# Rescheduling of the scan pass: earlier layernorm, scan and post steps, post-norm software-pipelined over five steps on the vector engine, and a two-part start-up layernorm

A Trainium2 kernel in raw Bass, reviewed for correctness before it was run.

## The reference

~~~python
import numpy as np
import jax
import jax.numpy as jnp
def _softmax(x, axis=-1):
    return jax.nn.softmax(x, axis=axis)
def _gelu(x):
    return jax.nn.gelu(x, approximate=True)
def _silu(x):
    return jax.nn.silu(x)
def _sigmoid(x):
    return jax.nn.sigmoid(x)
def _layernorm(x, axis=-1, eps=1e-05):
    m = jnp.mean(x, axis=axis, keepdims=True)
    v = jnp.var(x, axis=axis, keepdims=True)
    return (x - m) / jnp.sqrt(v + eps)
def _scatter_add(tgt, idx, src, axis=0):
    return tgt.at[idx].add(src)
def _segment_sum(src, seg, n):
    return jax.ops.segment_sum(src, seg, n)
kernel_name = 'mk_macaron_d1_jaxref_r4_948a5a'
def setup_inputs(seed: int=0):
    np.random.seed(seed)
    _w = jnp.asarray
    def _L0_attn_setup():
        import jax, jax.numpy as jnp
        import numpy as np
        B, T, D, K = (4, 512, 512, 4)
        LN_EPS = 1e-05
        def _gated_scan(lam, z):
            b, t, d = z.shape
            k = lam.shape[0]
            a = jnp.broadcast_to(lam.astype(z.dtype), (b, t, d, k))
            zb = jnp.broadcast_to(z[..., None], (b, t, d, k))
            def combine(c1, c2):
                a1, b1 = c1
                a2, b2 = c2
                return (a1 * a2, b2 + a2 * b1)
            _, m = jax.lax.associative_scan(combine, (a, zb), axis=1)
            return m
        key = jax.random.key(seed)
        k_x, k_w = jax.random.split(key, 2)
        x = jax.random.normal(k_x, (B, T, D), dtype=jnp.float32)
        W = jax.random.normal(k_w, (D, D), dtype=jnp.float32) / np.sqrt(D)
        lam0 = jnp.asarray([0.999, 0.99, 0.9, 0.999], dtype=jnp.float32)
        lam_logit = jnp.log(lam0 / (1.0 - lam0))
        eta = jnp.asarray([1.0, 1.0, 1.0, 0.1], dtype=jnp.float32)
        gamma = jnp.ones((D,), dtype=jnp.float32)
        beta = jnp.zeros((D,), dtype=jnp.float32)
        return {'x': x, 'W': W, 'lam_logit': lam_logit, 'eta': eta, 'gamma': gamma, 'beta': beta}
    _L0_attn_in = _L0_attn_setup()
    def _L0_ffn_setup():
        import jax, jax.numpy as jnp
        import numpy as np
        DIM_IN = 512
        DIM_HIDDEN = 2048
        key = jax.random.key(seed)
        k_x, k_g, k_u, k_d = jax.random.split(key, 4)
        s_in = 1.0 / np.sqrt(DIM_IN)
        s_hid = 1.0 / np.sqrt(DIM_HIDDEN)
        x = jax.random.normal(k_x, (4, 512, DIM_IN), dtype=jnp.float32)
        w_gate = jax.random.uniform(k_g, (DIM_HIDDEN, DIM_IN), jnp.float32, -s_in, s_in)
        w_up = jax.random.uniform(k_u, (DIM_HIDDEN, DIM_IN), jnp.float32, -s_in, s_in)
        w_down = jax.random.uniform(k_d, (DIM_IN, DIM_HIDDEN), jnp.float32, -s_hid, s_hid)
        return {'x': x, 'w_gate': w_gate, 'w_up': w_up, 'w_down': w_down}
    _L0_ffn_in = _L0_ffn_setup()
    _d = {'L0_attn_x': _L0_attn_in['x'], 'L0_attn_W': _L0_attn_in['W'], 'L0_attn_lam_logit': _L0_attn_in['lam_logit'], 'L0_attn_eta': _L0_attn_in['eta'], 'L0_attn_gamma': _L0_attn_in['gamma'], 'L0_attn_beta': _L0_attn_in['beta'], 'L0_ffn_w_gate': _L0_ffn_in['w_gate'], 'L0_ffn_w_up': _L0_ffn_in['w_up'], 'L0_ffn_w_down': _L0_ffn_in['w_down']}
    _x0 = _d['L0_attn_x']
    _d['L0_attn_x'] = jax.random.normal(jax.random.fold_in(jax.random.key(seed), 1), (4, 512, 512), dtype=_x0.dtype)
    del _x0
    return _d
def reference(L0_attn_x, L0_attn_W, L0_attn_lam_logit, L0_attn_eta, L0_attn_gamma, L0_attn_beta, L0_ffn_w_gate, L0_ffn_w_up, L0_ffn_w_down):
    def _L0_attn_ref(x, W, lam_logit, eta, gamma, beta):
        import jax, jax.numpy as jnp
        import numpy as np
        B, T, D, K = (4, 512, 512, 4)
        LN_EPS = 1e-05
        def _gated_scan(lam, z):
            b, t, d = z.shape
            k = lam.shape[0]
            a = jnp.broadcast_to(lam.astype(z.dtype), (b, t, d, k))
            zb = jnp.broadcast_to(z[..., None], (b, t, d, k))
            def combine(c1, c2):
                a1, b1 = c1
                a2, b2 = c2
                return (a1 * a2, b2 + a2 * b1)
            _, m = jax.lax.associative_scan(combine, (a, zb), axis=1)
            return m
        lam = jax.nn.sigmoid(lam_logit)
        z = jnp.einsum('btd,ed->bte', x, W)
        m = _gated_scan(lam, z)
        h = z + jnp.einsum('btdk,k->btd', m, eta)
        mu = jnp.mean(h, axis=-1, keepdims=True)
        var = jnp.mean(jnp.square(h - mu), axis=-1, keepdims=True)
        return gamma * (h - mu) * jax.lax.rsqrt(var + LN_EPS) + beta
    def _L0_ffn_ref(x, w_gate, w_up, w_down):
        import jax, jax.numpy as jnp
        import numpy as np
        DIM_IN = 512
        DIM_HIDDEN = 2048
        gate = jnp.einsum('bsd,hd->bsh', x, w_gate)
        up = jnp.einsum('bsd,hd->bsh', x, w_up)
        gated = jax.nn.silu(gate) * up
        return jnp.einsum('bsh,dh->bsd', gated, w_down)
    x = L0_attn_x
    x = x + 0.5 * _L0_ffn_ref(_layernorm(x, axis=-1), L0_ffn_w_gate, L0_ffn_w_up, L0_ffn_w_down)
    x = x + _L0_attn_ref(_layernorm(x, axis=-1), L0_attn_W, L0_attn_lam_logit, L0_attn_eta, L0_attn_gamma, L0_attn_beta)
    x = x + 0.5 * _L0_ffn_ref(_layernorm(x, axis=-1), L0_ffn_w_gate, L0_ffn_w_up, L0_ffn_w_down)
    return x
_drawn_inputs = setup_inputs
def setup_inputs(seed=0):
    import zlib
    import numpy as np
    out = dict(_drawn_inputs(seed))
    spreads = {'L0_attn_gamma': (1.0, 0.2), 'L0_attn_beta': (0.0, 0.1)}
    factors = {}
    for name, (base, spread) in spreads.items():
        noise = np.random.default_rng([zlib.crc32(name.encode()), seed]).standard_normal(out[name].shape)
        drawn = base * np.exp(spread * noise) if base else spread * noise
        out[name] = jnp.asarray(drawn.astype(out[name].dtype))
    for name, factor in factors.items():
        out[name] = (out[name] * factor).astype(out[name].dtype)
    return out
~~~

## The kernel before

This version passed the check below.

~~~python
from collections import namedtuple
from contextlib import ExitStack
import concourse.bass as bass
from concourse import mybir
F32 = mybir.dt.float32
F32R = mybir.dt.float32r
ALU = mybir.AluOpType
ACT = mybir.ActivationFunctionType
P = 128
EPS = 1e-5
Step = namedtuple("Step", "p odd t tp beside s sp tile f0 f done last")
def macaron_kernel(nc, x_in, w_ffn_in, w_scan_in, lam_logit_in, eta_in, gamma_in, beta_in, out):
    tiles, tokens, D = x_in.shape
    H = w_ffn_in.shape[0] * P
    K = lam_logit_in.shape[0]
    DT = D // P
    ST = tokens // P
    HT = H // P
    GU = 2 * DT * P
    LAST = HT - 1
    passes = 2 * tiles
    PRE, SCAN, POST = 2, 6, 11
    WARM = 24
    SQ = 32
    assert tokens == 512 and D == 512 and DT == ST == 4 and HT == 16 and tiles == 4 and K == 4
    with ExitStack() as ctx:
        def sb(name, shape, dt=F32):
            return ctx.enter_context(nc.sbuf_tensor(name, shape, dt))
        def sem(name):
            return ctx.enter_context(nc.semaphore(name))
        w_ffn = sb("w_ffn", [P, HT, GU + D])
        w_scan = sb("w_scan", [P, DT * P])
        w_scan_hi = sb("w_scan_hi", [P, DT * P], F32R)
        w_scan_lo = sb("w_scan_lo", [P, DT * P], F32R)
        gu_hi = sb("gu_hi", [P, 2, GU], F32R)
        gu_lo = sb("gu_lo", [P, 2, GU], F32R)
        dn_hi = sb("dn_hi", [P, 2, D], F32R)
        dn_lo = sb("dn_lo", [P, 2, D], F32R)
        xt_hi = sb("xt_hi", [P, 2, DT, tokens], F32R)
        xt_lo = sb("xt_lo", [P, 2, DT, tokens], F32R)
        hid = sb("hid", [P, 2, tokens])
        hid_hi = sb("hid_hi", [P, 2, tokens], F32R)
        hid_lo = sb("hid_lo", [P, 2, tokens], F32R)
        x_tok = sb("x_tok", [P, tiles * ST, D])
        rows = sb("rows", [P, 2, D])
        row_t = sb("row_t", [P, DT, P])
        scan_sum = sb("scan_sum", [P, DT, tokens])
        gamma = sb("gamma", [P, D])
        beta = sb("beta", [P, D])
        ident = sb("ident", [P, P])
        lam = sb("lam", [P, K])
        lam_tmp = sb("lam_tmp", [P, 2, K])
        eta = sb("eta", [P, K])
        minus_half = sb("minus_half", [P, ST])
        ln_stats = sb("ln_stats", [P, ST, 6])
        ln_mv = sb("ln_mv", [P, ST, 2])
        ln_ve = sb("ln_ve", [P, ST])
        ln_rstd = sb("ln_rstd", [P, ST])
        post_stats = sb("post_stats", [P, 6])
        post_mv = sb("post_mv", [P, 2])
        post_ve = sb("post_ve", [P, 1])
        post_rstd = sb("post_rstd", [P, 1])
        def bank(name):
            return ctx.enter_context(nc.psum_tensor(name, [P, 512], F32))
        gate_ps = bank("gate_ps")
        up_ps = bank("up_ps")
        down_ps = [bank(f"down_ps{q}") for q in range(ST)]
        aux_ps = [bank(f"aux_ps{q}") for q in range(2)]
        def by_tile(ps):
            return ps[:, :].rearrange("p (c n) -> p c n", c=DT)
        w_arrived = [sem(f"w_arrived{t}") for t in range(HT)]
        gate0_arrived = sem("gate0_arrived")
        gate0_hi_ready = sem("gate0_hi_ready")
        gate0_lo_ready = sem("gate0_lo_ready")
        last_down_done = sem("last_down_done")
        x0_arrived = [sem(f"x0_arrived{s}") for s in range(ST)]
        x_arrived = [sem(f"x_arrived{b}") for b in range(tiles)]
        lam_arrived = sem("lam_arrived")
        rows_arrived = sem("rows_arrived")
        w_scan_arrived = sem("w_scan_arrived")
        stored = sem("stored")
        ident_zero = sem("ident_zero")
        ident_ready = sem("ident_ready")
        exp_done = sem("exp_done")
        lam_steps = sem("lam_steps")
        gu_hi_ready = sem("gu_hi_ready")
        gu_lo_ready = sem("gu_lo_ready")
        dn_hi_ready = sem("dn_hi_ready")
        dn_lo_ready = sem("dn_lo_ready")
        gate_done = sem("gate_done")
        up_done = sem("up_done")
        down_done = sem("down_done")
        silu_done = sem("silu_done")
        hid_done = sem("hid_done")
        hid_hi_ready = sem("hid_hi_ready")
        hid_lo_ready = sem("hid_lo_ready")
        y_added = sem("y_added")
        ln_mv_done = sem("ln_mv_done")
        ln_ve_done = sem("ln_ve_done")
        ln_rstd_done = sem("ln_rstd_done")
        row_ready = sem("row_ready")
        turned = sem("turned")
        xt_hi_ready = sem("xt_hi_ready")
        xt_lo_ready = sem("xt_lo_ready")
        w_scan_hi_ready = sem("w_scan_hi_ready")
        w_scan_lo_ready = sem("w_scan_lo_ready")
        z_done = sem("z_done")
        z_bank_free = sem("z_bank_free")
        scan_steps = sem("scan_steps")
        scan_sum_ready = sem("scan_sum_ready")
        turned_back = sem("turned_back")
        post_mv_done = sem("post_mv_done")
        post_ve_done = sem("post_ve_done")
        post_rstd_done = sem("post_rstd_done")
        post_steps = sem("post_steps")
        def wait(eng, semaphore, n):
            if isinstance(n, int) and n <= 0:
                return
            eng.wait_ge(semaphore, n)
        def ln_count(f):
            return f - ST + 2
        def walk(eng, step, unroll_first=False, unroll_post=False):
            def run(t, count, beside, p, odd, tile, f, done, last=False, unroll=False):
                def pair(t, s, tp, n):
                    for u in range(n):
                        step(Step(p, odd, t + u, (tp + u) % 2, beside, s + u, u % 2, tile, f,
                                  f + s + u, done, last))
                if count <= 2 or unroll:
                    for s in range(0, count, 2):
                        pair(t + s, s, t % 2, min(2, count - s))
                else:
                    with eng.Fori(0, count // 2) as k:
                        pair(2 * k + t, 2 * k, t % 2, 2)
            def one_pass(p, odd, kind, tile, f, done, final=False):
                plain = dict(p=p, odd=odd, tile=tile, f=f, done=done)
                first = dict(plain, unroll=unroll_first and isinstance(p, int) and p == 0)
                if kind == "scan":
                    run(0, PRE, "", **first)
                    run(PRE, ST, "pre", **plain)
                    run(SCAN, DT, "scan", **plain)
                    run(SCAN + DT, POST - SCAN - DT, "", **plain)
                    run(POST, ST, "post", p, odd, tile, f + ST, done, unroll=unroll_post)
                    run(LAST, 1, "", last=final, **plain)
                else:
                    run(0, PRE, "", **first)
                    if kind == "ln":
                        run(PRE, ST, "ln", **first)
                        run(PRE + ST, LAST - 1 - PRE - ST, "", **first)
                    else:
                        run(PRE, LAST - 1 - PRE, "", **first)
                    run(LAST - 1, 1, "", **plain)
                    run(LAST, 1, "", last=final, **plain)
            one_pass(0, 0, "ln", 1, ST, None)
            one_pass(1, 1, "scan", 0, 2 * ST, 0)
            with eng.Fori(1, tiles - 1) as i:
                one_pass(2 * i, 0, "ln", i + 1, 12 * i + 4, i)
                one_pass(2 * i + 1, 1, "scan", i, 12 * i + 8, i - 1)
            one_pass(passes - 2, 0, "scan", tiles - 1, 12 * (tiles - 1) + 4, tiles - 1)
            one_pass(passes - 1, 1, "", None, 12 * tiles, tiles - 2, final=True)
        block = ctx.enter_context(nc.Block())
        @block.sync
        def _(sp):
            x_v = x_in.rearrange("b (s p) d -> b p s d", p=P)
            out_v = out.rearrange("b (s p) d -> b p s d", p=P)
            def load_w(t):
                sp.dma_start(w_ffn[:, t, :], w_ffn_in[t]).then_inc(w_arrived[t], 16)
            def load_x(b):
                sp.dma_start(x_tok[:, b * ST:(b + 1) * ST, :], x_v[b]).then_inc(x_arrived[b], 16)
            def load_w_scan(tile, j):
                wait(sp, w_scan_lo_ready, tile * DT + j)
                sp.dma_start(w_scan[:, :], w_scan_in[j]).then_inc(w_scan_arrived, 16)
            def store(b, p):
                sp.wait_ge(y_added, (p + 1) * ST)
                sp.dma_start(out_v[b], x_tok[:, bass.ds(b * ST, ST), :]).then_inc(stored, 16)
            for s in range(ST):
                sp.dma_start(x_tok[:, s, :], x_v[0, :, s, :]).then_inc(x0_arrived[s], 16)
            sp.dma_start(w_ffn[:, 0, 0:DT * P], w_ffn_in[0, :, 0:DT * P]).then_inc(gate0_arrived, 16)
            sp.dma_start(w_ffn[:, 0, DT * P:GU + D], w_ffn_in[0, :, DT * P:GU + D]).then_inc(w_arrived[0], 16)
            load_w(1)
            load_w(2)
            load_x(1)
            for t in range(3, HT):
                load_w(t)
            for row, row_in, n in ((eta, eta_in, K), (gamma, gamma_in, D), (beta, beta_in, D)):
                sp.dma_start(row[:, :], row_in.rearrange("(o d) -> o d", o=1).to_broadcast([P, n])
                             ).then_inc(rows_arrived, 16)
            for b in range(2, tiles):
                load_x(b)
            for j in range(DT):
                load_w_scan(0, j)
            with sp.Fori(1, tiles - 1) as i:
                store(i - 1, 2 * i)
                with sp.Fori(0, DT) as j:
                    load_w_scan(i, j)
            for j in range(DT):
                load_w_scan(tiles - 1, j)
            store(tiles - 2, passes - 2)
            for q in range(ST):
                sp.wait_ge(y_added, (passes - 1) * ST + q + 1)
                sp.dma_start(out_v[tiles - 1, :, q, :], x_tok[:, (tiles - 1) * ST + q, :]).then_inc(stored, 16)
            sp.wait_ge(stored, 16 * (tiles - 1 + ST))
        @block.scalar
        def _(act):
            def split_gu(p, t, slot, g):
                if isinstance(p, int) and p == 0:
                    act.wait_ge(w_arrived[t], 16)
                wait(act, up_done, g - 1)
                act.copy(gu_hi[:, slot, :], w_ffn[:, t, 0:GU]).then_inc(gu_hi_ready, 1)
            def split_xt(f, slot, s, xt):
                act.wait_ge(turned, f + 1)
                act.copy(xt_hi[:, slot, :, bass.ds(s * P, P)], xt).then_inc(xt_hi_ready, 1)
            def step(c):
                g = c.p * HT + c.t
                if not c.last:
                    last = isinstance(c.t, int) and c.t == LAST
                    if last:
                        split_gu(c.p + 1, 0, (c.tp + 1) % 2, g + 1)
                    else:
                        split_gu(c.p, c.t + 1, (c.tp + 1) % 2, g + 1)
                wait(act, down_done, g - 1)
                act.copy(dn_hi[:, c.tp, :], w_ffn[:, c.t, GU:GU + D]).then_inc(dn_hi_ready, 1)
                act.wait_ge(gate_done, g + 1)
                wait(act, hid_lo_ready, g - 1)
                act.activation(hid[:, c.tp, :], gate_ps[:, :], ACT.Silu).then_inc(silu_done, 1)
                if c.beside == "scan":
                    act.wait_ge(w_scan_arrived, (c.tile * DT + c.s) * 16 + 16)
                    act.copy(w_scan_hi[:, :], w_scan[:, :]).then_inc(w_scan_hi_ready, 1)
                act.wait_ge(hid_done, g + 1)
                wait(act, down_done, g - 1)
                act.copy(hid_hi[:, c.tp, :], hid[:, c.tp, :]).then_inc(hid_hi_ready, 1)
                if c.beside in ("ln", "pre", "post"):
                    split_xt(c.f, 1 - c.odd, c.s, row_t[:, :, :] if c.beside != "post" else by_tile(aux_ps[1]))
            act.dma_start(lam_tmp[:, 0, :], lam_logit_in.rearrange("(o k) -> o k", o=1).to_broadcast([P, K])
                          ).then_inc(lam_arrived, 16)
            act.wait_ge(lam_arrived, 16)
            act.activation(lam_tmp[:, 1, :], lam_tmp[:, 0, :], ACT.Exp, scale=-1.0).then_inc(exp_done, 1)
            act.wait_ge(gate0_arrived, 16)
            act.copy(gu_hi[:, 0, 0:DT * P], w_ffn[:, 0, 0:DT * P]).then_inc(gate0_hi_ready, 1)
            for s in range(ST):
                split_xt(s, 0, s, by_tile(down_ps[s]))
            act.wait_ge(w_arrived[0], 16)
            act.copy(gu_hi[:, 0, DT * P:GU], w_ffn[:, 0, DT * P:GU]).then_inc(gu_hi_ready, 1)
            walk(act, step, unroll_first=True)
        @block.gpsimd
        def _(pool):
            def ln(f, u):
                pool.wait_ge(ln_ve_done, ln_count(f))
                pool.tensor_tensor(ln_rstd[:, u:u + 1], ln_ve[:, u:u + 1], minus_half[:, 0:1], ALU.pow
                                   ).then_inc(ln_rstd_done, 1)
            def post_norm(n):
                pool.wait_ge(post_ve_done, n + 1)
                pool.tensor_tensor(post_rstd[:, :], post_ve[:, :], minus_half[:, 0:1], ALU.pow
                                   ).then_inc(post_rstd_done, 1)
            def split_gu(t, slot, g):
                pool.wait_ge(gu_hi_ready, g + 1)
                pool.tensor_tensor(gu_lo[:, slot, :], w_ffn[:, t, 0:GU], gu_hi[:, slot, :].bitcast(F32),
                                   ALU.subtract).then_inc(gu_lo_ready, 1)
            def step(c):
                g = c.p * HT + c.t
                if c.beside in ("ln", "pre"):
                    ln(c.f, c.sp)
                if c.beside == "post":
                    post_norm(c.tile * ST + c.s)
                if not c.last:
                    last = isinstance(c.t, int) and c.t == LAST
                    split_gu(0 if last else c.t + 1, (c.tp + 1) % 2, g + 1)
                if c.beside == "post":
                    ln(c.f, c.sp)
                pool.wait_ge(dn_hi_ready, g + 1)
                pool.tensor_tensor(dn_lo[:, c.tp, :], w_ffn[:, c.t, GU:GU + D], dn_hi[:, c.tp, :].bitcast(F32),
                                   ALU.subtract).then_inc(dn_lo_ready, 1)
                if c.beside == "scan":
                    pool.wait_ge(w_scan_hi_ready, c.tile * DT + c.s + 1)
                    pool.tensor_tensor(w_scan_lo[:, :], w_scan[:, :], w_scan_hi[:, :].bitcast(F32),
                                       ALU.subtract).then_inc(w_scan_lo_ready, 1)
            pool.memset(ident[:, :], 0.0).then_inc(ident_zero, 1)
            pool.memset(minus_half[:, :], -0.5).then_inc(ident_zero, 1)
            pool.wait_ge(ident_zero, 2)
            pool.affine_select(out=ident[:, :], in_=ident[:, :], compare_op=ALU.not_equal, fill=1.0, base=0,
                               pattern=[[-1, P]], channel_multiplier=1).then_inc(ident_ready, 1)
            pool.wait_ge(ln_ve_done, 1)
            pool.tensor_tensor(ln_rstd[:, :], ln_ve[:, :], minus_half[:, :], ALU.pow
                               ).then_inc(ln_rstd_done, 1)
            pool.wait_ge(gate0_hi_ready, 1)
            pool.tensor_tensor(gu_lo[:, 0, 0:DT * P], w_ffn[:, 0, 0:DT * P], gu_hi[:, 0, 0:DT * P].bitcast(F32),
                               ALU.subtract).then_inc(gate0_lo_ready, 1)
            pool.wait_ge(gu_hi_ready, 1)
            pool.tensor_tensor(gu_lo[:, 0, DT * P:GU], w_ffn[:, 0, DT * P:GU],
                               gu_hi[:, 0, DT * P:GU].bitcast(F32), ALU.subtract).then_inc(gu_lo_ready, 1)
            walk(pool, step)
        @block.vector
        def _(dve):
            def stats(f, u, x):
                dve.bn_stats(ln_stats[:, u, :], x)
                dve.drain()
                dve.bn_aggr(ln_mv[:, u, :], ln_stats[:, u, :]).then_inc(ln_mv_done, 1)
                dve.wait_ge(ln_mv_done, f + 1)
                dve.tensor_scalar(ln_ve[:, u:u + 1], ln_mv[:, u, 1:2], EPS, None, ALU.add).then_inc(ln_ve_done, 1)
            def norm(f, u, x, row):
                dve.wait_ge(ln_rstd_done, ln_count(f))
                dve.tensor_scalar(row, x, ln_mv[:, u, 0:1], ln_rstd[:, u:u + 1], ALU.subtract,
                                  ALU.mult).then_inc(row_ready, 1)
            def turn(f):
                dve.wait_ge(row_ready, f + 1)
                dve.transpose(rows[:, 1, :], rows[:, 0, :])
                blocks = rows[:, 1, :].rearrange("p (c n) -> p c n", c=DT)
                dve.drain()
                dve.wait_ge(xt_hi_ready, f)
                for tok in range(0, P, SQ):
                    for feat in range(0, P, SQ):
                        last = dve.tensor_copy(row_t[feat:feat + SQ, :, tok:tok + SQ],
                                               blocks[tok:tok + SQ, :, feat:feat + SQ])
                last.then_inc(turned, 1)
            def split_xt(f, slot, s, xt):
                dve.wait_ge(xt_hi_ready, f + 1)
                dst = bass.ds(s * P, P)
                dve.tensor_tensor(xt_lo[:, slot, :, dst], xt,
                                  xt_hi[:, slot, :, dst].bitcast(F32), ALU.subtract).then_inc(xt_lo_ready, 1)
            def scan(c):
                n = c.tile * DT + c.s
                z = aux_ps[c.sp][:, :]
                total = scan_sum[:, c.s, :]
                def m(k):
                    return dve.tensor_tensor_scan(rows[:, k % 2, :], lam[:, k:k + 1].to_broadcast([P, tokens]),
                                                  z, 0.0, ALU.mult, ALU.add)
                def add(k, to):
                    return dve.scalar_tensor_tensor(total, rows[:, k % 2, :], eta[:, k:k + 1], to, ALU.mult,
                                                    ALU.add)
                dve.wait_ge(rows_arrived, 48)
                dve.drain()
                dve.wait_ge(z_done, n + 1)
                m(0).then_inc(scan_steps, 1)
                m(1).then_inc(scan_steps, 1)
                dve.wait_ge(scan_steps, n * 6 + 1)
                add(0, z).then_inc(scan_steps, 1)
                dve.wait_ge(scan_steps, n * 6 + 3)
                m(2).then_inc(scan_steps, 1)
                add(1, total).then_inc(scan_steps, 1)
                dve.wait_ge(scan_steps, n * 6 + 5)
                m(3).then_inc(z_bank_free, 1)
                add(2, total).then_inc(scan_steps, 1)
                dve.wait_ge(z_bank_free, n + 3)
                dve.wait_ge(scan_steps, n * 6 + 6)
                add(3, total).then_inc(scan_sum_ready, 1)
            def post(c):
                n = c.tile * ST + c.s
                x = x_tok[:, c.tile * ST + c.s, :]
                dve.wait_ge(turned_back, n + 1)
                dve.bn_stats(post_stats[:, :], aux_ps[0][:, :])
                dve.drain()
                dve.bn_aggr(post_mv[:, :], post_stats[:, :]).then_inc(post_mv_done, 1)
                dve.wait_ge(post_mv_done, n + 1)
                dve.tensor_scalar(post_ve[:, :], post_mv[:, 1:2], EPS, None, ALU.add).then_inc(post_ve_done, 1)
                dve.wait_ge(turned, c.f - 1)
                dve.scalar_tensor_tensor(rows[:, c.sp, :], aux_ps[0][:, :], post_mv[:, 0:1], gamma[:, :],
                                         ALU.subtract, ALU.mult).then_inc(post_steps, 1)
                dve.wait_ge(post_steps, n * 3 + 1)
                dve.wait_ge(post_rstd_done, n + 1)
                dve.scalar_tensor_tensor(rows[:, c.sp, :], rows[:, c.sp, :], post_rstd[:, 0:1], beta[:, :],
                                         ALU.mult, ALU.add).then_inc(post_steps, 1)
                dve.wait_ge(post_steps, n * 3 + 2)
                dve.tensor_tensor(x, x, rows[:, c.sp, :], ALU.add).then_inc(post_steps, 1)
            def add_y(p, b):
                dve.wait_ge(down_done, (p + 1) * HT)
                for q in range(ST):
                    x = x_tok[:, b * ST + q, :]
                    dve.scalar_tensor_tensor(x, down_ps[q][:, :], 0.5, x, ALU.mult, ALU.add).then_inc(y_added, 1)
            def step(c):
                g = c.p * HT + c.t
                if c.beside == "ln":
                    for b in (1,) if isinstance(c.p, int) and c.p == 0 else range(2, tiles):
                        dve.wait_ge(x_arrived[b], 16)
                if c.beside == "post":
                    post(c)
                if c.beside in ("pre", "post"):
                    dve.drain()
                if c.beside in ("ln", "pre", "post"):
                    x = x_tok[:, c.tile * ST + c.s, :]
                    stats(c.f, c.sp, x)
                    if c.beside == "post":
                        dve.wait_ge(turned, c.f - 1)
                        norm(c.f, c.sp, x, rows[:, c.sp, :])
                    else:
                        dve.wait_ge(turned, c.f)
                        norm(c.f, c.sp, x, rows[:, 0, :])
                        turn(c.f)
                dve.wait_ge(silu_done, g + 1)
                dve.wait_ge(up_done, g + 1)
                dve.tensor_tensor(hid[:, c.tp, :], hid[:, c.tp, :], up_ps[:, :], ALU.mult).then_inc(hid_done, 1)
                dve.wait_ge(hid_hi_ready, g + 1)
                wait(dve, down_done, g - 1)
                dve.tensor_tensor(hid_lo[:, c.tp, :], hid[:, c.tp, :], hid_hi[:, c.tp, :].bitcast(F32),
                                  ALU.subtract).then_inc(hid_lo_ready, 1)
                if isinstance(c.t, int) and c.t == 0 and c.done is not None:
                    add_y(c.p - 1, c.done)
                if c.beside in ("ln", "pre", "post"):
                    split_xt(c.f, 1 - c.odd, c.s, row_t[:, :, :] if c.beside != "post" else by_tile(aux_ps[1]))
                if c.beside == "scan":
                    scan(c)
            dve.memset(post_mv[:, :], 0.0).then_inc(z_bank_free, 1)
            dve.memset(post_ve[:, :], 0.0).then_inc(z_bank_free, 1)
            for s in range(ST):
                dve.wait_ge(x0_arrived[s], 16)
                dve.bn_stats(ln_stats[:, s, :], x_tok[:, s, :])
            dve.drain()
            for s in range(ST):
                dve.bn_aggr(ln_mv[:, s, :], ln_stats[:, s, :]).then_inc(ln_mv_done, 1)
            dve.wait_ge(ln_mv_done, ST)
            dve.tensor_scalar(ln_ve[:, :], ln_mv[:, :, 1], EPS, None, ALU.add).then_inc(ln_ve_done, 1)
            dve.wait_ge(ln_rstd_done, 1)
            for s in range(ST):
                dve.tensor_scalar(scan_sum[:, s, :], x_tok[:, s, :], ln_mv[:, s, 0:1], ln_rstd[:, s:s + 1],
                                  ALU.subtract, ALU.mult).then_inc(row_ready, 1)
            for s in range(ST):
                split_xt(s, 0, s, by_tile(down_ps[s]))
            dve.wait_ge(exp_done, 1)
            dve.tensor_scalar(lam_tmp[:, 0, :], lam_tmp[:, 1, :], 1.0, None, ALU.add).then_inc(lam_steps, 1)
            dve.wait_ge(lam_steps, 1)
            dve.reciprocal(lam[:, :], lam_tmp[:, 0, :]).then_inc(lam_steps, 1)
            dve.wait_ge(lam_steps, 2)
            walk(dve, step)
            for q in range(ST):
                x = x_tok[:, (tiles - 1) * ST + q, :]
                dve.wait_ge(last_down_done, q + 1)
                dve.scalar_tensor_tensor(x, down_ps[q][:, :], 0.5, x, ALU.mult, ALU.add).then_inc(y_added, 1)
        @block.tensor
        def _(pe):
            def three(dst, a_hi, a_lo, b_hi, b_lo, start, stop):
                pe.matmul(dst, a_hi, b_hi, start=start, stop=False)
                pe.matmul(dst, a_hi, b_lo, start=False, stop=False)
                return pe.matmul(dst, a_lo, b_hi, start=False, stop=stop)
            def turn(f, row, ps):
                pe.wait_ge(row_ready, f + 1)
                for c in range(DT):
                    last = pe.transpose(ps[:, c * P:(c + 1) * P], row[:, c * P:(c + 1) * P], ident[:, :])
                last.then_inc(turned, 1)
            def down(slot, g, start, stop, final=False):
                pe.wait_ge(hid_lo_ready, g + 1)
                pe.wait_ge(dn_lo_ready, g + 1)
                for q in range(ST):
                    a = slice(q * P, (q + 1) * P)
                    last = three(down_ps[q][:, :], hid_hi[:, slot, a], hid_lo[:, slot, a], dn_hi[:, slot, :],
                                 dn_lo[:, slot, :], start, stop)
                    if final:
                        last.then_inc(last_down_done, 1)
                if not final:
                    last.then_inc(down_done, 1)
            def step(c):
                g = c.p * HT + c.t
                at = c.t if isinstance(c.t, int) else None
                if c.beside == "post":
                    pe.wait_ge(scan_sum_ready, (c.tile + 1) * DT)
                    wait(pe, post_steps, (c.tile * ST + c.s) * 3)
                    for e in range(DT):
                        last = pe.transpose(aux_ps[0][:, e * P:(e + 1) * P],
                                            scan_sum[:, e, c.s * P:(c.s + 1) * P], ident[:, :])
                    last.then_inc(turned_back, 1)
                if at == 0:
                    pe.wait_ge(xt_hi_ready, c.f0)
                for base, dst, free, done in ((0, gate_ps, silu_done, gate_done),
                                              (DT * P, up_ps, hid_done, up_done)):
                    if at == 0 and isinstance(c.p, int) and c.p == 0 and dst is gate_ps:
                        pe.wait_ge(gate0_lo_ready, 1)
                    else:
                        pe.wait_ge(gu_lo_ready, g + 1)
                    wait(pe, free, g)
                    w = [slice(base + k * P, base + (k + 1) * P) for k in range(DT)]
                    if at == 0 and dst is gate_ps:
                        for k in range(DT):
                            pe.matmul(dst[:, :], gu_hi[:, c.tp, w[k]], xt_hi[:, c.odd, k, :], start=k == 0,
                                      stop=False)
                            pe.matmul(dst[:, :], gu_lo[:, c.tp, w[k]], xt_hi[:, c.odd, k, :], start=False,
                                      stop=False)
                        pe.wait_ge(xt_lo_ready, c.f0)
                        for k in range(DT):
                            last = pe.matmul(dst[:, :], gu_hi[:, c.tp, w[k]], xt_lo[:, c.odd, k, :],
                                             start=False, stop=k == DT - 1)
                    else:
                        for k in range(DT):
                            last = three(dst[:, :], gu_hi[:, c.tp, w[k]], gu_lo[:, c.tp, w[k]],
                                         xt_hi[:, c.odd, k, :], xt_lo[:, c.odd, k, :], k == 0, k == DT - 1)
                    last.then_inc(done, 1)
                if at == 0:
                    if c.done is not None:
                        down((c.tp + 1) % 2, g - 1, False, True)
                else:
                    if at == 1:
                        wait(pe, y_added, c.p * ST)
                    down((c.tp + 1) % 2, g - 1, at == 1, False)
                if c.beside == "post":
                    pe.wait_ge(xt_lo_ready, c.f)
                    turn(c.f, rows[:, c.sp, :], aux_ps[1])
                if c.beside == "scan":
                    unit = c.tile * DT + c.s
                    if c.sp == 0:
                        pe.wait_ge(xt_lo_ready, c.f0 + ST)
                    pe.wait_ge(w_scan_lo_ready, unit + 1)
                    pe.wait_ge(z_bank_free, unit + 1)
                    for k in range(DT):
                        a = slice(k * P, (k + 1) * P)
                        last = three(aux_ps[c.sp][:, :], w_scan_hi[:, a], w_scan_lo[:, a],
                                     xt_hi[:, 1 - c.odd, k, :], xt_lo[:, 1 - c.odd, k, :], k == 0, k == DT - 1)
                    last.then_inc(z_done, 1)
            pe.wait_ge(ident_ready, 1)
            for _ in range(WARM):
                pe.matmul(gate_ps[:, 0:P], ident[:, :], ident[:, :], start=True, stop=True)
            for f in range(ST):
                turn(f, scan_sum[:, f, :], down_ps[f])
            walk(pe, step, unroll_post=True)
            down(LAST % 2, passes * HT - 1, False, True, final=True)
def kernel(**inputs):
    import numpy as np
    import concourse.bacc as bacc
    from concourse.bass_utils import run_bass_kernel_spmd
    def tiles_of(w):
        r, f = w.shape
        return w.reshape(r // P, P, f // P, P).transpose(0, 3, 2, 1)
    x = np.ascontiguousarray(inputs["L0_attn_x"])
    gate = tiles_of(np.asarray(inputs["L0_ffn_w_gate"]))
    up = tiles_of(np.asarray(inputs["L0_ffn_w_up"]))
    down = np.asarray(inputs["L0_ffn_w_down"])
    n = gate.shape[0]
    w_ffn = np.concatenate([gate.reshape(n, P, -1), up.reshape(n, P, -1), down.T.reshape(n, P, -1)], axis=2)
    w_scan = tiles_of(np.asarray(inputs["L0_attn_W"]))
    arrays = {
        "x_in": x,
        "w_ffn_in": np.ascontiguousarray(w_ffn),
        "w_scan_in": np.ascontiguousarray(w_scan.reshape(w_scan.shape[0], P, -1)),
        "lam_logit_in": np.ascontiguousarray(inputs["L0_attn_lam_logit"]),
        "eta_in": np.ascontiguousarray(inputs["L0_attn_eta"]),
        "gamma_in": np.ascontiguousarray(inputs["L0_attn_gamma"]),
        "beta_in": np.ascontiguousarray(inputs["L0_attn_beta"]),
    }
    nc = bacc.Bacc("TRN2", target_bir_lowering=False, num_devices=1, dynamic_dma_scratch_size=1024)
    args = [nc.dram_tensor(name, a.shape, F32, kind="ExternalInput").ap() for name, a in arrays.items()]
    out = nc.dram_tensor("out", x.shape, F32, kind="ExternalOutput").ap()
    macaron_kernel(nc, *args, out)
    r = run_bass_kernel_spmd(nc, [arrays], core_ids=[0])
    return r.results[0]["out"]
~~~

## The change

The change shortens the critical path of the passes that run the scan beside the FFN. The layernorm, scan and post stages each start one step earlier. The post stage spreads its four row blocks over five steps, so that one block's second normalisation and transpose overlap the next block's post-norm. The transpose of the final rows moves from the tensor engine to the vector engine through `row_t`, which frees `aux_ps[1]` so that the turned-back scan sums can alternate between two banks. At start-up the first layernorm is done in two halves, so that the pool engine's `pow` overlaps the vector engine's statistics.

~~~diff
--- before.py
+++ after.py
@@ -18,9 +18,9 @@
     HT = H // P
     GU = 2 * DT * P
     LAST = HT - 1
     passes = 2 * tiles
-    PRE, SCAN, POST = 2, 6, 11
+    LN, PRE, SCAN, POST = 2, 1, 5, 10
     WARM = 24
     SQ = 32
     assert tokens == 512 and D == 512 and DT == ST == 4 and HT == 16 and tiles == 4 and K == 4
     with ExitStack() as ctx:
@@ -117,10 +117,10 @@
             if isinstance(n, int) and n <= 0:
                 return
             eng.wait_ge(semaphore, n)
         def ln_count(f):
-            return f - ST + 2
-        def walk(eng, step, unroll_first=False, unroll_post=False):
+            return f - ST + 3
+        def walk(eng, step, unroll_first=False):
             def run(t, count, beside, p, odd, tile, f, done, last=False, unroll=False):
                 def pair(t, s, tp, n):
                     for u in range(n):
                         step(Step(p, odd, t + u, (tp + u) % 2, beside, s + u, u % 2, tile, f,
@@ -138,17 +138,19 @@
                     run(0, PRE, "", **first)
                     run(PRE, ST, "pre", **plain)
                     run(SCAN, DT, "scan", **plain)
                     run(SCAN + DT, POST - SCAN - DT, "", **plain)
-                    run(POST, ST, "post", p, odd, tile, f + ST, done, unroll=unroll_post)
+                    for s in range(ST + 1):
+                        step(Step(p, odd, POST + s, (POST + s) % 2, "post", s, s % 2, tile, f + ST,
+                                  f + ST + s, done, False))
                     run(LAST, 1, "", last=final, **plain)
                 else:
-                    run(0, PRE, "", **first)
+                    run(0, LN, "", **first)
                     if kind == "ln":
-                        run(PRE, ST, "ln", **first)
-                        run(PRE + ST, LAST - 1 - PRE - ST, "", **first)
+                        run(LN, ST, "ln", **first)
+                        run(LN + ST, LAST - 1 - LN - ST, "", **first)
                     else:
-                        run(PRE, LAST - 1 - PRE, "", **first)
+                        run(LN, LAST - 1 - LN, "", **first)
                     run(LAST - 1, 1, "", **plain)
                     run(LAST, 1, "", last=final, **plain)
             one_pass(0, 0, "ln", 1, ST, None)
             one_pass(1, 1, "scan", 0, 2 * ST, 0)
@@ -227,10 +229,12 @@
                     act.copy(w_scan_hi[:, :], w_scan[:, :]).then_inc(w_scan_hi_ready, 1)
                 act.wait_ge(hid_done, g + 1)
                 wait(act, down_done, g - 1)
                 act.copy(hid_hi[:, c.tp, :], hid[:, c.tp, :]).then_inc(hid_hi_ready, 1)
-                if c.beside in ("ln", "pre", "post"):
-                    split_xt(c.f, 1 - c.odd, c.s, row_t[:, :, :] if c.beside != "post" else by_tile(aux_ps[1]))
+                if c.beside in ("ln", "pre"):
+                    split_xt(c.f, 1 - c.odd, c.s, row_t[:, :, :])
+                if c.beside == "post" and c.s > 0:
+                    split_xt(c.f - 1, 1 - c.odd, c.s - 1, row_t[:, :, :])
             act.dma_start(lam_tmp[:, 0, :], lam_logit_in.rearrange("(o k) -> o k", o=1).to_broadcast([P, K])
                           ).then_inc(lam_arrived, 16)
             act.wait_ge(lam_arrived, 16)
             act.activation(lam_tmp[:, 1, :], lam_tmp[:, 0, :], ACT.Exp, scale=-1.0).then_inc(exp_done, 1)
@@ -258,18 +262,18 @@
             def step(c):
                 g = c.p * HT + c.t
                 if c.beside in ("ln", "pre"):
                     ln(c.f, c.sp)
-                if c.beside == "post":
+                if c.beside == "post" and c.s < ST:
                     post_norm(c.tile * ST + c.s)
                 if not c.last:
                     last = isinstance(c.t, int) and c.t == LAST
                     split_gu(0 if last else c.t + 1, (c.tp + 1) % 2, g + 1)
-                if c.beside == "post":
-                    ln(c.f, c.sp)
                 pool.wait_ge(dn_hi_ready, g + 1)
                 pool.tensor_tensor(dn_lo[:, c.tp, :], w_ffn[:, c.t, GU:GU + D], dn_hi[:, c.tp, :].bitcast(F32),
                                    ALU.subtract).then_inc(dn_lo_ready, 1)
+                if c.beside == "post" and c.s < ST:
+                    ln(c.f, c.sp)
                 if c.beside == "scan":
                     pool.wait_ge(w_scan_hi_ready, c.tile * DT + c.s + 1)
                     pool.tensor_tensor(w_scan_lo[:, :], w_scan[:, :], w_scan_hi[:, :].bitcast(F32),
                                        ALU.subtract).then_inc(w_scan_lo_ready, 1)
@@ -277,11 +281,12 @@
             pool.memset(minus_half[:, :], -0.5).then_inc(ident_zero, 1)
             pool.wait_ge(ident_zero, 2)
             pool.affine_select(out=ident[:, :], in_=ident[:, :], compare_op=ALU.not_equal, fill=1.0, base=0,
                                pattern=[[-1, P]], channel_multiplier=1).then_inc(ident_ready, 1)
-            pool.wait_ge(ln_ve_done, 1)
-            pool.tensor_tensor(ln_rstd[:, :], ln_ve[:, :], minus_half[:, :], ALU.pow
-                               ).then_inc(ln_rstd_done, 1)
+            for u in range(0, ST, 2):
+                pool.wait_ge(ln_ve_done, u // 2 + 1)
+                pool.tensor_tensor(ln_rstd[:, u:u + 2], ln_ve[:, u:u + 2], minus_half[:, u:u + 2], ALU.pow
+                                   ).then_inc(ln_rstd_done, 1)
             pool.wait_ge(gate0_hi_ready, 1)
             pool.tensor_tensor(gu_lo[:, 0, 0:DT * P], w_ffn[:, 0, 0:DT * P], gu_hi[:, 0, 0:DT * P].bitcast(F32),
                                ALU.subtract).then_inc(gate0_lo_ready, 1)
             pool.wait_ge(gu_hi_ready, 1)
@@ -299,11 +304,12 @@
             def norm(f, u, x, row):
                 dve.wait_ge(ln_rstd_done, ln_count(f))
                 dve.tensor_scalar(row, x, ln_mv[:, u, 0:1], ln_rstd[:, u:u + 1], ALU.subtract,
                                   ALU.mult).then_inc(row_ready, 1)
-            def turn(f):
+            def turn_blocks(f):
                 dve.wait_ge(row_ready, f + 1)
                 dve.transpose(rows[:, 1, :], rows[:, 0, :])
+            def place_blocks(f):
                 blocks = rows[:, 1, :].rearrange("p (c n) -> p c n", c=DT)
                 dve.drain()
                 dve.wait_ge(xt_hi_ready, f)
                 for tok in range(0, P, SQ):
@@ -343,24 +349,33 @@
                 dve.wait_ge(scan_steps, n * 6 + 6)
                 add(3, total).then_inc(scan_sum_ready, 1)
             def post(c):
                 n = c.tile * ST + c.s
-                x = x_tok[:, c.tile * ST + c.s, :]
-                dve.wait_ge(turned_back, n + 1)
-                dve.bn_stats(post_stats[:, :], aux_ps[0][:, :])
-                dve.drain()
-                dve.bn_aggr(post_mv[:, :], post_stats[:, :]).then_inc(post_mv_done, 1)
-                dve.wait_ge(post_mv_done, n + 1)
-                dve.tensor_scalar(post_ve[:, :], post_mv[:, 1:2], EPS, None, ALU.add).then_inc(post_ve_done, 1)
-                dve.wait_ge(turned, c.f - 1)
-                dve.scalar_tensor_tensor(rows[:, c.sp, :], aux_ps[0][:, :], post_mv[:, 0:1], gamma[:, :],
-                                         ALU.subtract, ALU.mult).then_inc(post_steps, 1)
-                dve.wait_ge(post_steps, n * 3 + 1)
-                dve.wait_ge(post_rstd_done, n + 1)
-                dve.scalar_tensor_tensor(rows[:, c.sp, :], rows[:, c.sp, :], post_rstd[:, 0:1], beta[:, :],
-                                         ALU.mult, ALU.add).then_inc(post_steps, 1)
-                dve.wait_ge(post_steps, n * 3 + 2)
-                dve.tensor_tensor(x, x, rows[:, c.sp, :], ALU.add).then_inc(post_steps, 1)
+                if c.s < ST:
+                    x = x_tok[:, c.tile * ST + c.s, :]
+                    dve.wait_ge(turned_back, n + 1)
+                    dve.bn_stats(post_stats[:, :], aux_ps[c.sp][:, :])
+                    dve.drain()
+                    dve.bn_aggr(post_mv[:, :], post_stats[:, :]).then_inc(post_mv_done, 1)
+                    dve.wait_ge(post_mv_done, n + 1)
+                    dve.tensor_scalar(post_ve[:, :], post_mv[:, 1:2], EPS, None, ALU.add).then_inc(post_ve_done, 1)
+                if c.s > 0:
+                    norm(c.f - 1, 1 - c.sp, x_tok[:, c.tile * ST + c.s - 1, :], rows[:, 0, :])
+                    turn_blocks(c.f - 1)
+                if c.s < ST:
+                    dve.scalar_tensor_tensor(rows[:, 0, :], aux_ps[c.sp][:, :], post_mv[:, 0:1], gamma[:, :],
+                                             ALU.subtract, ALU.mult).then_inc(post_steps, 1)
+                if c.s > 0:
+                    place_blocks(c.f - 1)
+                if c.s < ST:
+                    dve.wait_ge(post_steps, n * 3 + 1)
+                    dve.wait_ge(post_rstd_done, n + 1)
+                    dve.scalar_tensor_tensor(rows[:, 0, :], rows[:, 0, :], post_rstd[:, 0:1], beta[:, :],
+                                             ALU.mult, ALU.add).then_inc(post_steps, 1)
+                    dve.wait_ge(post_steps, n * 3 + 2)
+                    dve.tensor_tensor(x, x, rows[:, 0, :], ALU.add).then_inc(post_steps, 1)
+                    dve.drain()
+                    stats(c.f, c.sp, x)
             def add_y(p, b):
                 dve.wait_ge(down_done, (p + 1) * HT)
                 for q in range(ST):
                     x = x_tok[:, b * ST + q, :]
@@ -371,20 +386,16 @@
                     for b in (1,) if isinstance(c.p, int) and c.p == 0 else range(2, tiles):
                         dve.wait_ge(x_arrived[b], 16)
                 if c.beside == "post":
                     post(c)
-                if c.beside in ("pre", "post"):
+                if c.beside == "pre":
                     dve.drain()
-                if c.beside in ("ln", "pre", "post"):
+                if c.beside in ("ln", "pre"):
                     x = x_tok[:, c.tile * ST + c.s, :]
                     stats(c.f, c.sp, x)
-                    if c.beside == "post":
-                        dve.wait_ge(turned, c.f - 1)
-                        norm(c.f, c.sp, x, rows[:, c.sp, :])
-                    else:
-                        dve.wait_ge(turned, c.f)
-                        norm(c.f, c.sp, x, rows[:, 0, :])
-                        turn(c.f)
+                    norm(c.f, c.sp, x, rows[:, 0, :])
+                    turn_blocks(c.f)
+                    place_blocks(c.f)
                 dve.wait_ge(silu_done, g + 1)
                 dve.wait_ge(up_done, g + 1)
                 dve.tensor_tensor(hid[:, c.tp, :], hid[:, c.tp, :], up_ps[:, :], ALU.mult).then_inc(hid_done, 1)
                 dve.wait_ge(hid_hi_ready, g + 1)
@@ -392,26 +403,35 @@
                 dve.tensor_tensor(hid_lo[:, c.tp, :], hid[:, c.tp, :], hid_hi[:, c.tp, :].bitcast(F32),
                                   ALU.subtract).then_inc(hid_lo_ready, 1)
                 if isinstance(c.t, int) and c.t == 0 and c.done is not None:
                     add_y(c.p - 1, c.done)
-                if c.beside in ("ln", "pre", "post"):
-                    split_xt(c.f, 1 - c.odd, c.s, row_t[:, :, :] if c.beside != "post" else by_tile(aux_ps[1]))
+                if c.beside in ("ln", "pre"):
+                    split_xt(c.f, 1 - c.odd, c.s, row_t[:, :, :])
+                if c.beside == "post" and c.s > 0:
+                    split_xt(c.f - 1, 1 - c.odd, c.s - 1, row_t[:, :, :])
                 if c.beside == "scan":
                     scan(c)
             dve.memset(post_mv[:, :], 0.0).then_inc(z_bank_free, 1)
             dve.memset(post_ve[:, :], 0.0).then_inc(z_bank_free, 1)
-            for s in range(ST):
-                dve.wait_ge(x0_arrived[s], 16)
-                dve.bn_stats(ln_stats[:, s, :], x_tok[:, s, :])
-            dve.drain()
-            for s in range(ST):
-                dve.bn_aggr(ln_mv[:, s, :], ln_stats[:, s, :]).then_inc(ln_mv_done, 1)
-            dve.wait_ge(ln_mv_done, ST)
-            dve.tensor_scalar(ln_ve[:, :], ln_mv[:, :, 1], EPS, None, ALU.add).then_inc(ln_ve_done, 1)
-            dve.wait_ge(ln_rstd_done, 1)
-            for s in range(ST):
-                dve.tensor_scalar(scan_sum[:, s, :], x_tok[:, s, :], ln_mv[:, s, 0:1], ln_rstd[:, s:s + 1],
-                                  ALU.subtract, ALU.mult).then_inc(row_ready, 1)
+            def first_stats(u):
+                for s in (u, u + 1):
+                    dve.wait_ge(x0_arrived[s], 16)
+                    dve.bn_stats(ln_stats[:, s, :], x_tok[:, s, :])
+                dve.drain()
+                for s in (u, u + 1):
+                    dve.bn_aggr(ln_mv[:, s, :], ln_stats[:, s, :]).then_inc(ln_mv_done, 1)
+                dve.wait_ge(ln_mv_done, u + 2)
+                dve.tensor_scalar(ln_ve[:, u:u + 2], ln_mv[:, u:u + 2, 1], EPS, None, ALU.add
+                                  ).then_inc(ln_ve_done, 1)
+            def first_norm(u):
+                dve.wait_ge(ln_rstd_done, u // 2 + 1)
+                for s in (u, u + 1):
+                    dve.tensor_scalar(scan_sum[:, s, :], x_tok[:, s, :], ln_mv[:, s, 0:1], ln_rstd[:, s:s + 1],
+                                      ALU.subtract, ALU.mult).then_inc(row_ready, 1)
+            for u in range(0, ST, 2):
+                first_stats(u)
+            for u in range(0, ST, 2):
+                first_norm(u)
             for s in range(ST):
                 split_xt(s, 0, s, by_tile(down_ps[s]))
             dve.wait_ge(exp_done, 1)
             dve.tensor_scalar(lam_tmp[:, 0, :], lam_tmp[:, 1, :], 1.0, None, ALU.add).then_inc(lam_steps, 1)
@@ -447,13 +467,13 @@
                     last.then_inc(down_done, 1)
             def step(c):
                 g = c.p * HT + c.t
                 at = c.t if isinstance(c.t, int) else None
-                if c.beside == "post":
+                if c.beside == "post" and c.s < ST:
                     pe.wait_ge(scan_sum_ready, (c.tile + 1) * DT)
-                    wait(pe, post_steps, (c.tile * ST + c.s) * 3)
+                    wait(pe, post_steps, (c.tile * ST + c.s - 1) * 3)
                     for e in range(DT):
-                        last = pe.transpose(aux_ps[0][:, e * P:(e + 1) * P],
+                        last = pe.transpose(aux_ps[c.sp][:, e * P:(e + 1) * P],
                                             scan_sum[:, e, c.s * P:(c.s + 1) * P], ident[:, :])
                     last.then_inc(turned_back, 1)
                 if at == 0:
                     pe.wait_ge(xt_hi_ready, c.f0)
@@ -486,11 +506,8 @@
                 else:
                     if at == 1:
                         wait(pe, y_added, c.p * ST)
                     down((c.tp + 1) % 2, g - 1, at == 1, False)
-                if c.beside == "post":
-                    pe.wait_ge(xt_lo_ready, c.f)
-                    turn(c.f, rows[:, c.sp, :], aux_ps[1])
                 if c.beside == "scan":
                     unit = c.tile * DT + c.s
                     if c.sp == 0:
                         pe.wait_ge(xt_lo_ready, c.f0 + ST)
@@ -505,9 +522,9 @@
             for _ in range(WARM):
                 pe.matmul(gate_ps[:, 0:P], ident[:, :], ident[:, :], start=True, stop=True)
             for f in range(ST):
                 turn(f, scan_sum[:, f, :], down_ps[f])
-            walk(pe, step, unroll_post=True)
+            walk(pe, step)
             down(LAST % 2, passes * HT - 1, False, True, final=True)
 def kernel(**inputs):
     import numpy as np
     import concourse.bacc as bacc
~~~

## The check

The check is the build for the chip, then a run in the instruction-level simulator with its race detector on. The run must end, and the outputs must be finite and agree with the reference within bounds. The ways it can end:

A. it passes
B. a data race: two accesses to the same memory (SBUF, PSUM or DRAM) that nothing orders, a PSUM bank conflict among them
C. a semaphore race: a wait that different increments can meet, or an increment or clear that is not ordered with a wait and can change what the wait sees
D. deadlock or hang: instructions wait on each other for ever, whether the build finds the cycle, the simulator stops, or the run times out
E. NaN or inf turns up in an output or on the way
F. wrong values: finite, but they differ from the reference by more than the check allows
G. a read of memory that was never written or still holds another tile's data, or an access out of bounds
H. the build refuses the kernel: no space, an operand or instruction that the hardware rules do not allow, or a check of the builder such as low-precision accumulation
I. the chip stops the program with an error

## The review, before the run

**Least trusted: `down_ps` at step 1 of a scan pass.** `PRE` falls from 2 to 1, so a scan pass runs `run(0, 1, "")` and then `run(1, 4, "pre")`. Four steps without `unroll` take the branch `with eng.Fori(0, count // 2) as k`, with `pair(2 * k + t, ...)`. Step 1 therefore has a register-valued `c.t`. The tensor engine computes `at = c.t if isinstance(c.t, int) else None`, so `at` is None on that trip. Two actions depend on `at == 1`, and both vanish in passes 1, 3, 5 and 6:

- `wait(pe, y_added, c.p * ST)` is not emitted.
- `down(..., at == 1, False)` gets `start=False`.

Ordering in pass 1 (g = 17 at step 1):
- On DVE, step 0 does `hid` (`hid_done` = 17), then `hid_lo` (`hid_lo_ready` = 17). Only afterwards does `add_y(0, 0)` read `down_ps[0..3]` and increment `y_added`.
- On PE, step 1 waits for `gu_lo_ready` 18, `silu_done` 17, `hid_done` 17, `hid_lo_ready` 17 and `dn_lo_ready` 17, then writes `down_ps[0..3]`.
- Both DVE counts are reached before `add_y`.
- The pool engine produces `gu_lo` 18 and `dn_lo` 17 in its own step 0. Its first wait on later DVE work is `ln(...)` in step 1, which comes after both.

No chain runs from the DVE reads to the PE writes. This is an unordered read and write of the same PSUM banks.

The missing `start` is a second fault at the same place. The Trainium skill's PSUM page says that a matmul without the first flag adds wherever the written bit is set. On a chip, pass 1 would add onto pass 0's sum, giving finite but wrong values. The race is met first, during simulation.

The `ln` and plain passes keep `LN = 2`, so their step 1 is still a Python integer.

**Checked and found safe**
- Step layout: 0; pre 1–4; scan 5–8; 9; post 10–14; 15. That is sixteen steps, and the slot parity `t % 2` holds.
- Start-up: `ln_ve_done` and `ln_rstd_done` now reach 2, and `ln_count(4)` = 3 matches. `ln_mv_done` waits are 2, then 4.
- Post counts: `post_steps` rises 3 per block, `turned_back` waits n+1, and `turned` and `xt_hi_ready` go from 12 to 16 in pass 1. Pass 2 waits for `f0` = 16.
- `aux_ps[c.sp]`: the wait on `(n - 1) * 3` covers block n−2, the last post user of that bank. The next tile's scan waits for `xt_lo_ready` at `c.f0 + ST`, which follows every post read.
- `row_t`: `place_blocks` waits for `xt_hi_ready` f against the ACT read, and drains against DVE's own read.
- Removing the `turned` wait in ln/pre: the drains in `stats` and `place_blocks` separate reuse of `rows`.
- Fifth post step: `1 - c.sp` = 1, row 3 and `c.f - 1` = 15 are all right. Pool, PE and the first half of DVE `post` are guarded by `c.s < ST`.
- Deadlock in post: pool's `ln(c.f)` needs DVE `stats` of the same step. That needs `post_norm`, issued earlier in pool's step. `norm(f - 1)` needs pool's previous step only. No cycle found.
- Slices `u:u + 2` match in shape, and no new memory is allocated.

**Smaller doubt:** in `post`, `scalar_tensor_tensor(rows[:, 0, :], ...)` follows the transpose that reads `rows[:, 0, :]` with no drain or wait. This is a write after a read on one in-order engine. It is probably tolerated, and it comes later than the first fault.

Chances: A 3%, B 78%, C 2%, D 3%, E 1%, F 10%, G 1%, H 1%, I 1%.

Forecast: B.

## The result

The version failed with a data race.

~~~text
PsumBankConflict: PSUM bank conflict (core 0): PE WRITE(down_ps0) and the earlier DVE READ(down_ps0) both use PSUM bank 2, partitions 0-31, and nothing orders them: the earlier instruction is DVE instruction #145 and engine PE is only synchronized with DVE instructions through #144. Two engines may not access one 2048-byte PSUM bank within the same 32-partition quadrant at the same time, reads included and whether or not their bytes overlap (here partitions 0-127 on DVE and 0-127 on PE): the bank is one single-ported RAM per partition and the hardware does not arbitrate. On trn2 the NEFF runs to completion and NRT reports TRAINIUM_NC_ERROR_TYPE_PSUM_COLLISION (NRT_EXEC_COMPLETED_WITH_ERR, code 1004), a colliding read can return corrupted data and a colliding Activation or DVE write is mostly dropped; measured for every pairing of a PE write, an Activation read or write and a DVE read or write in one block, clean across quadrants and across banks. Order the two with a semaphore wait, or put them on different banks. (neuron-cc's scheduler fences such pairs, in a pass concourse does not run; Tile serializes the accesses to each PSUM bank.)
Prior Instruction I-2730 : DVE TensorScalarPtr wait:S[down_done]>=16 out=[dt.float32@x_tok_set:[[8192, 128], [1, 512]]] in=[dt.float32@down_ps0_set:[[512, 128], [1, 512]], 0.5, dt.float32@x_tok_set:[[8192, 128], [1, 512]]] op0=AluOpType.mult reverse0=False op1=AluOpType.add reverse1=False apply_transpose=False is_tensor_scalar_addr=False is_scalar_tensor_tensor=True is_tensor_tensor_scan=False negate_second_output=False  update:S[y_added]++1
Current Instruction I-5036 :  PE Matmult wait:S[dn_lo_ready]>=R[PE_tmp_5005] out=[dt.float32@down_ps0_set:[[512, 128], [1, 512]]] in=[dt.float32r@dn_hi_set:[[1024, 128], [1, 512]], dt.float32r@hid_hi_set:[[1024, 128], [1, 128]]] start_tensor_calc=False stop_tensor_calc=False tile_size=(128, 128) tile_position=(0, 0) 
~~~

## The repair

A later version passed the same check. Against the failing version:

~~~diff
--- before.py
+++ after.py
@@ -119,7 +119,7 @@
             eng.wait_ge(semaphore, n)
         def ln_count(f):
             return f - ST + 3
-        def walk(eng, step, unroll_first=False):
+        def walk(eng, step, unroll_first=False, unroll_pre=False):
             def run(t, count, beside, p, odd, tile, f, done, last=False, unroll=False):
                 def pair(t, s, tp, n):
                     for u in range(n):
@@ -136,7 +136,7 @@
                 first = dict(plain, unroll=unroll_first and isinstance(p, int) and p == 0)
                 if kind == "scan":
                     run(0, PRE, "", **first)
-                    run(PRE, ST, "pre", **plain)
+                    run(PRE, ST, "pre", unroll=unroll_pre, **plain)
                     run(SCAN, DT, "scan", **plain)
                     run(SCAN + DT, POST - SCAN - DT, "", **plain)
                     for s in range(ST + 1):
@@ -308,9 +308,9 @@
             def turn_blocks(f):
                 dve.wait_ge(row_ready, f + 1)
                 dve.transpose(rows[:, 1, :], rows[:, 0, :])
+                dve.drain()
             def place_blocks(f):
                 blocks = rows[:, 1, :].rearrange("p (c n) -> p c n", c=DT)
-                dve.drain()
                 dve.wait_ge(xt_hi_ready, f)
                 for tok in range(0, P, SQ):
                     for feat in range(0, P, SQ):
@@ -523,7 +523,7 @@
                 pe.matmul(gate_ps[:, 0:P], ident[:, :], ident[:, :], start=True, stop=True)
             for f in range(ST):
                 turn(f, scan_sum[:, f, :], down_ps[f])
-            walk(pe, step)
+            walk(pe, step, unroll_pre=True)
             down(LAST % 2, passes * HT - 1, False, True, final=True)
 def kernel(**inputs):
     import numpy as np
~~~

## Which parts matter

Each of these was run through the same check:

- only the part of the repair at lines 122 to 122 (from `def walk(eng, step, unroll_first=False):`) of the failing version: failed with a data race, as before
- only the part of the repair at lines 311 to 313 (from `def place_blocks(f):`) of the failing version: failed with a data race, as before
- the repair without its part at lines 139 to 139 (from `run(PRE, ST, "pre", **plain)`) of the failing version: failed with a data race, as before
- the repair without its part at lines 311 to 313 (from `def place_blocks(f):`) of the failing version: failed with a data race ("RaceCondition: Single-core race (core 0) / WRITE(rows) without proper synchronization with prior op READ(rows) which is DVE instruction #302, but this WRITE is only synchronized with DVE instructions through #301. / Prior Instruction I-3001 : DVE StreamTranspose wait:S[row_ready]>=13 out=[dt.float32@rows_set+512:[[1024, 128], [1, 512]]] in=[dt.float32@rows_set:[[1024, 128], [1, 512]]] ")
- the repair without its part at lines 526 to 526 (from `walk(pe, step)`) of the failing version: failed with a data race, as before

## Why

**The fault.** `PRE` falls from 2 to 1, so a scan pass now calls `run(0, 1, "")` and then `run(1, 4, "pre")`. Four steps exceed `if count <= 2 or unroll:`, so they go into `with eng.Fori(0, count // 2) as k:`. There `2 * k + t` makes `c.t` a register value already at step 1.

On the tensor engine, `at = c.t if isinstance(c.t, int) else None` then gives None. Two things tied to `at == 1` disappear from scan passes:
- the wait `wait(pe, y_added, c.p * ST)`;
- the start flag passed by `down((c.tp + 1) % 2, g - 1, at == 1, False)`.

With the old value, steps 0 and 1 were both emitted by `run(0, PRE, "")` with Python integers, so both were present.

**How the message comes about.** The prior instruction waits for `down_done` >= 16. In `add_y(p, b)` that is `(p + 1) * HT` with p = 0, so it is the call made at step 0 of pass 1. It reads `down_ps0` and increments `y_added`.

The current instruction is the first matmul of `down` at step 1 of pass 1 (g = 17). Its `dn_lo_ready` wait is register-valued and it shows `start_tensor_calc=False`. Before it, PE has waited for `silu_done` 17, `hid_done` 17 and `hid_lo_ready` 17. DVE's `hid_lo` subtraction of step 0 raises the last of these, and in code order it stands directly before `add_y`. That fits "only synchronized with DVE instructions through #144" while the read is #145. The following step would have waited for `hid_lo_ready` 18, which comes after `add_y`, so step 1 is the trip reported.

**What cures it.** The repair has three connected lines: the `unroll_pre` parameter, `run(PRE, ST, "pre", unroll=unroll_pre, **plain)` and `walk(pe, step, unroll_pre=True)`. With them, PE emits the pre steps with integer `c.t`. In pass 1 it waits for `y_added` >= 4 and starts a fresh accumulation. Leaving out the `run` line or the `walk` call brings the same failure back, and the signature alone does nothing. This cures the fault: the order and the flag are both restored. The other engines may keep the loop, since only PE tests for step 1.

**A second race.** Moving `dve.drain()` from `place_blocks` to the end of `turn_blocks` has no effect on the PSUM fault; alone, it fails as before. It is still needed: without it the run fails on `WRITE(rows)` after the transpose that reads `rows`.

That transpose waits for `row_ready` >= 13, so f = 12, which is `turn_blocks(c.f - 1)` in the second post step of pass 1. The next write to `rows` in code order is `dve.scalar_tensor_tensor(rows[:, 0, :], aux_ps[c.sp][:, :], ...)`. In the failing version the drain came only after it, inside `place_blocks`. The moved drain precedes that write and still stands between the transpose and the block copies.

**Not settled.** No run isolated the missing start flag. That it would add pass 0's sums to pass 1's is read from the code and the flag's rules. The same omission in passes 3, 5 and 6 follows from the code but is not shown failing.

## On a chip

Yes for the PSUM fault: the tool message and the Trainium skill's PSUM page say a collision is not arbitrated, ends with error 1004 and can corrupt the read, though whether the two accesses overlap depends on timing. Whatever the timing, the missing start flag would make the new sums accumulate onto the previous pass's by that page's rules (not run). Nothing shown settles whether the second race, a write after a read on the one vector engine, does harm on a chip.

## The review in hindsight

The review named the cause and the letter. The deciding step was "Step 1 therefore has a register-valued `c.t`", followed by checking that both DVE counts PE waits for are reached before `add_y`.

One real flaw is the closing doubt. It found the unguarded write to `rows[:, 0, :]` after the transpose, then judged it "probably tolerated". The run without the moved drain shows the checker rejects it.

The kernel's own code pointed the other way. In `scan`, `dve.wait_ge(scan_steps, n * 6 + 3)` stands before `m(2)`, which overwrites the row that `add(0, z)` read on the same engine. The wait for `n * 6 + 5` does the same before `m(3)`. The new post code had no such wait or drain at the matching place.

## What to carry to other kernels

When a schedule constant moves a step from unrolled code into a hardware loop, search every `isinstance(..., int)` test and every comparison such as `at == 1`: a register value can silently drop the waits and start flags tied to that step. Count which step numbers remain Python integers on each engine separately.

When instructions are interleaved, check each rewritten buffer for earlier reads on the same engine as well. Here the checker wanted an ordering, which the repair gives by a drain, between a vector-engine read and the next vector-engine write of `rows`.
